# A change to a kernel

A Trainium2 kernel in Tile for eight cores. Each change is traced through the code before it is run; then its result is given, and at the end why.

## The inputs

From the reference program:

~~~python
kernel_name = 'mk_seq_preln_d2_jaxref_r8_393f93'
~~~

The reference program's inputs, by name, type and shape, before any split over the cores:

~~~text
L0_attn_x: bfloat16 [16, 512, 128]
L0_attn_w_dw: bfloat16 [128, 3]
L0_attn_w_pw: bfloat16 [128, 128]
L0_attn_w_qkv: bfloat16 [384, 128]
L0_attn_w_o: bfloat16 [128, 128]
L0_attn_w_gate: bfloat16 [128, 128]
L0_attn_b_gate: bfloat16 [128]
L0_attn_ln_g: bfloat16 [128]
L0_attn_ln_b: bfloat16 [128]
L0_attn_w_moe_gate: bfloat16 [4, 128]
L0_attn_w1: bfloat16 [4, 512, 128]
L0_attn_b1: bfloat16 [4, 512]
L0_attn_w2: bfloat16 [4, 128, 512]
L0_attn_b2: bfloat16 [4, 128]
L0_ffn_gate_w: bfloat16 [8, 128]
L0_ffn_expert_w1: bfloat16 [8, 128, 256]
L0_ffn_expert_w2: bfloat16 [8, 256, 128]
L0_ffn_ln_gamma: bfloat16 [128]
L0_ffn_ln_beta: bfloat16 [128]
L1_attn_Wq: bfloat16 [128, 128]
L1_attn_Wk: bfloat16 [128, 128]
L1_attn_Wv: bfloat16 [128, 128]
L1_ffn_wr: bfloat16 [128, 8]
L1_ffn_br: bfloat16 [8]
L1_ffn_w1: bfloat16 [8, 128, 512]
L1_ffn_b1: bfloat16 [8, 512]
L1_ffn_w2: bfloat16 [8, 512, 128]
L1_ffn_b2: bfloat16 [8, 128]
~~~

## The kernel

This version passes the check below.

~~~python
import numpy as np
from contextlib import ExitStack
from concourse import mybir
BF = mybir.dt.bfloat16
F16 = mybir.dt.float16
F32 = mybir.dt.float32
AF = mybir.ActivationFunctionType
OP = mybir.AluOpType
AX = mybir.AxisListType
D = 128
NB = 2
T = 512
NC = 4
H = 16
CAP = 128
REDO = 128
PTG = (7,)
WARM = 8
ORDER = "a0 w b0 a1 q0 c0 p k M0 M2 b1 q1 d0 M1 M3 c1 d1 l e0 R0 e1 R1 X0 X1 g0 g1 S0 S1 Y0 Y1"
def input_shard_spec():
    return {"L0_attn_x": (("core_a", "core_b", "hbm"), None, None)}
def _consts():
    ca, cb, c32 = {}, {}, {}
    p = np.arange(128)
    ca["ident"] = np.eye(128)
    ca["rot"] = np.zeros((128, 128))
    for i in range(64):
        ca["rot"][2 * i + 1, 2 * i] = -1.0
        ca["rot"][2 * i, 2 * i + 1] = 1.0
    ca["sel0"] = (p[:, None] == 0) * np.ones((1, 128))
    inv = (1.0 / 10000.0 ** (np.arange(0, 8, 2, dtype=np.float32) / np.float32(8))).astype(np.float32)
    theta = (np.arange(T, dtype=np.float32)[None, :] * inv[(p % 8) // 2][:, None]).astype(np.float32)
    cb["cos"] = np.cos(theta.astype(np.float64))
    cb["sin"] = np.sin(theta.astype(np.float64))
    cb["mask64"] = ((p % 64)[:, None] <= np.arange(64)[None, :])
    cb["bd"] = (p[:, None] // 8 == np.arange(144)[None, :] // 9)
    cb["upper"] = (p[:, None] < p[None, :])
    c32["ident32"] = np.eye(128)
    c32["center"] = np.eye(128) - 1.0 / 128.0
    c32["slotp"] = p[:, None] + 128.0 * np.arange(8)[None, :]
    c32["hm"] = ((p % 32)[:, None] // 8 == np.arange(4)[None, :])
    c32["ebase"] = np.broadcast_to(128.0 * np.arange(8)[None, :], (128, 8))
    c32["rev"] = np.broadcast_to(8.0 - np.arange(8)[None, :], (128, 8))
    return ca, cb, c32
def kernel(tc, ins, outs):
    nc = tc.nc
    with ExitStack() as es:
        final = build(tc, ins, es)
        gather(tc, es, final, outs[0])
def gather(tc, es, final, out):
    nc = tc.nc
    pool = es.enter_context(tc.sbuf_pool(name="gat", bufs=1))
    o = out.rearrange("(r b) (p c) d -> b p r c d", b=NB, c=NC)
    every = [pool.tile([128, 8, 2 * D], BF, name=f"every{k}") for k in range(4)]
    with tc.collective(replica_groups=[list(range(8))], shared_outs=[e[:] for e in every], sems=4) as cc:
        for k in range(4):
            cc.remote_dma_broadcast_einops(
                every[k][:], final[k // 2][k % 2][:].rearrange("p c d -> p (c d)"),
                remote_sem=cc.sems[k], repeat="R p f -> S p R f")
        for k in range(4):
            cc.wait_inc(cc.sems[k], 16, acquire=[every[k][:]])
            cs = slice(2 * (k % 2), 2 * (k % 2) + 2)
            for q in range(2):
                nc.sync.dma_start(out=o[k // 2, :, 4 * q:4 * q + 4, cs], in_=every[k][:, 4 * q:4 * q + 4].rearrange("p r (c d) -> p r c d", d=D))
def build(tc, ins, es, dbg=None):
    nc = tc.nc
    V, S, G, P = nc.vector, nc.scalar, nc.gpsimd, nc.tensor
    wp = es.enter_context(tc.sbuf_pool(name="wp", bufs=1))
    ps = es.enter_context(tc.psum_pool(name="ps", bufs=2))
    cur = [0]
    def sm(dt=F32, n=512):
        return ps.tile([128, n], dt, name="sm%d" % cur[0], bufs=4)
    cnt = [0]
    cache = {}
    shared = [None]
    def sb(shape, dt, name):
        if shared[0] is not None:
            key = (shared[0], name, str(dt), tuple(shape))
            if key not in cache:
                cache[key] = wp.tile(shape, dt, name=f"{name}_s{len(cache)}")
            return cache[key]
        cnt[0] += 1
        return wp.tile(shape, dt, name=f"{name}_{cnt[0]}")
    NBUF = {"k1": 9, "k2": 6, "hid": 4, "PT": 1, "m2": 4, "xs": 4, "qm": 1, "state": 1}
    def sh(shape, dt, name):
        return wp.tile(shape, dt, name=name + "_%d" % cur[0], bufs=NBUF[name])
    def k1(shape, dt=F16):
        n = int(np.prod(shape[1:]))
        v = sh([128, 576], dt, "k1")[:, :n]
        if len(shape) == 3:
            v = v.rearrange("p (a b) -> p a b", b=shape[2])
        elif len(shape) == 4:
            v = v.rearrange("p (a b c) -> p a b c", b=shape[2], c=shape[3])
        return v
    def k2(shape):
        t = sh([128, NC, D], F32, "k2")
        return t if len(shape) == 3 else t[:].rearrange("p a b -> p (a b)")
    blk = ExitStack()
    blk.enter_context(tc.block(schedule_with_timeline_sim=True))
    xin = []
    for b in range(NB):
        cur[0] = b
        xin.append(k1([128, NC, D], BF))
    ca, cb, c32 = _consts()
    nhalf = sb([128, 4], F32, "nhalf")
    V.memset(nhalf[:], -0.5)
    def cload(dct, dt, npdt, name):
        offs, n = {}, 0
        for k, v in dct.items():
            offs[k] = (n, v.shape[1])
            n += v.shape[1]
        arr = np.concatenate([np.asarray(v, dtype=np.float64) for v in dct.values()], axis=1).astype(npdt)
        t = sb([128, n], dt, name)
        nc.sync.dma_start(out=t[:], in_=nc.inline_tensor(arr, name=name)[:, :])
        return {k: t[:, o:o + w] for k, (o, w) in offs.items()}
    wnat = sb([128, 7, D], BF, "wnat")
    wdw = sb([128, 3], BF, "wdw")
    rows = sb([14, D], BF, "rows")
    b1n = sb([4, 512], BF, "b1n")
    RB, RG, RE, RR, RB2, RC2 = 0, 512, 640, 768, 776, 1288
    row1 = sb([128, 1288 + 1024], BF, "row1")
    gb1 = sb([128, 512], BF, "gb1")
    e8 = sb([128, 1024], F16, "e8")
    iota = sb([128, 1024], F16, "iota")
    ones = sb([128, 128], F16, "ones")
    frac = sb([128, 1], F16, "frac")
    ld = nc.sync.dma_start
    V.memset(row1[:], 0.0)
    V.memset(ones[:], 1.0)
    V.memset(frac[:], 1.0 / 128.0)
    G.memset(gb1[:], 0.0)
    G.iota(iota[:], pattern=[[1, 1024]], base=0, channel_multiplier=0, allow_small_or_imprecise_dtypes=True)
    G.memset(e8[:], 0.0)
    warm = ps.tile([128, 512], F32, name="sm0", bufs=4)
    for i in range(WARM):
        P.matmul(warm[:], ones[:], frac[:].broadcast_to([128, 512]), start=True, stop=True)
    for b in range(NB):
        ld(out=xin[b][:], in_=ins["L0_attn_x"][b].rearrange("(p c) d -> p c d", c=NC))
    k16 = cload(ca, F16, np.float16, "ca")
    k32 = cload(c32, F32, np.float32, "c32")
    ld(out=wnat[:, 0], in_=ins["L0_attn_w_pw"][:, :])
    ld(out=wdw[:], in_=ins["L0_attn_w_dw"][:, :])
    ld(out=wnat[:, 1:4], in_=ins["L0_attn_w_qkv"].rearrange("(k p) d -> p k d", p=128))
    k16.update(cload(cb, F16, np.float16, "cb"))
    wr = sb([128, 8], BF, "wr")
    ld(out=wr[:], in_=ins["L1_ffn_wr"][:, :])
    ld(out=wnat[:, 4], in_=ins["L0_attn_w_gate"][:, :])
    ld(out=wnat[:, 5], in_=ins["L0_attn_w_o"][:, :])
    ld(out=rows[0:1], in_=ins["L0_attn_ln_g"][:].unsqueeze(0))
    ld(out=rows[1:2], in_=ins["L0_attn_ln_b"][:].unsqueeze(0))
    ld(out=rows[2:6], in_=ins["L0_attn_w_moe_gate"][:, :])
    ld(out=rows[6:14], in_=ins["L0_ffn_gate_w"][:, :])
    ld(out=row1[0:1, RB:RB + 512].rearrange("p (c d) -> p c d", d=D), in_=ins["L0_attn_b_gate"][:].unsqueeze(0).unsqueeze(1).broadcast_to([1, 4, 128]))
    ld(out=b1n[:], in_=ins["L0_attn_b1"][:, :])
    cur[0] = 0
    w1n = sh([128, 4, 512], BF, "hid")
    ld(out=w1n[:], in_=ins["L0_attn_w1"].rearrange("e (p f) d -> p e (f d)", f=4))
    cur[0] = 1
    w2n = sh([128, 4, 512], BF, "hid")
    ld(out=w2n[:], in_=ins["L0_attn_w2"].rearrange("e p f -> p e f"))
    ld(out=row1[0:1, RB2:RB2 + 512], in_=ins["L0_attn_b2"].rearrange("e d -> (e d)").unsqueeze(0))
    ld(out=row1[0:1, RG:RG + 128], in_=ins["L0_ffn_ln_gamma"][:].unsqueeze(0))
    ld(out=row1[0:1, RE:RE + 128], in_=ins["L0_ffn_ln_beta"][:].unsqueeze(0))
    ld(out=row1[0:1, RR:RR + 8], in_=ins["L1_ffn_br"][:].unsqueeze(0))
    fw1 = sb([128, 8, 256], BF, "fw1")
    ld(out=fw1[:], in_=ins["L0_ffn_expert_w1"].rearrange("e p h -> p e h"))
    fw2 = sb([128, 8, 256], BF, "fw2")
    ld(out=fw2[:], in_=ins["L0_ffn_expert_w2"].rearrange("e (p f) d -> p e (f d)", f=2))
    wqk = sb([128, 2, D], BF, "wqk")
    ld(out=wqk[:, 0], in_=ins["L1_attn_Wq"][:, :])
    ld(out=wqk[:, 1], in_=ins["L1_attn_Wk"][:, :])
    ld(out=wnat[:, 6], in_=ins["L1_attn_Wv"][:, :])
    gw1 = sb([128, 8, 512], BF, "gw1")
    ld(out=gw1[:], in_=ins["L1_ffn_w1"].rearrange("e p f -> p e f"))
    gw2 = sb([128, 8, 512], BF, "gw2")
    ld(out=gw2[:], in_=ins["L1_ffn_w2"].rearrange("e (p f) d -> p e (f d)", f=4))
    ld(out=row1[0:1, RC2:RC2 + 1024], in_=ins["L1_ffn_b2"].rearrange("e d -> (e d)").unsqueeze(0))
    ld(out=gb1[0:8], in_=ins["L1_ffn_b1"][:, :])
    ident = k16["ident"]
    ident32 = k32["ident32"]
    eidx = sb([128, 32], F16, "eidx")
    identb = sb([128, 128], BF, "identb")
    sel0 = sb([128, 128], BF, "sel0")
    wdw32 = sb([128, 3], F32, "wdw32")
    wconv = sb([128, 3, D], BF, "wconv")
    def prep_conv():
        V.tensor_copy(out=identb[:], in_=ident)
        V.tensor_copy(out=wdw32[:], in_=wdw[:])
        pt = sm(BF, 1024)
        P.transpose(pt[:, 0:128], wnat[:, 0], identb[:])
        for j in range(3):
            V.tensor_scalar(wconv[:, j], pt[:, 0:128], wdw32[:, j:j + 1], None, op0=OP.mult)
        V.tensor_copy(out=sel0[:], in_=k16["sel0"])
    wT = sb([128, 6, D], BF, "wT")
    colw = sb([128, 32], F32, "colw")
    wmg = sb([128, 4], BF, "wmg")
    def prep_w():
        pt = sm(BF, 1024)
        for i in range(1, 6):
            P.transpose(pt[:, i * 128 - 128:i * 128], wnat[:, i], identb[:])
        S.activation(wT[:, 0:4], pt[:, 0:512].rearrange("p (a b) -> p a b", b=128), AF.Copy)
        S.activation(wT[:, 4], pt[:, 384:512], AF.Copy, scale=-1.0)
        S.activation(wT[:, 5], pt[:, 512:640], AF.Copy, scale=0.5)
    def late_consts():
        V.tensor_copy(out=eidx[:].rearrange("p (c e) -> p c e", e=8), in_=iota[:, 0:8].unsqueeze(1).broadcast_to([128, NC, 8]))
        V.tensor_copy(out=e8[0:8].rearrange("p (e i) -> p e i", i=128), in_=ident[0:8, 0:8].unsqueeze(2).broadcast_to([8, 8, 128]))
    def prep_cols():
        pt = sm(BF, 1024)
        P.transpose(pt[:, 0:14], rows[:], identb[0:14, 0:14])
        for f in range(4):
            P.transpose(pt[:, 16 + 4 * f:20 + 4 * f], b1n[:].rearrange("e (p f) -> e f p", f=4)[:, f], identb[0:4, 0:4])
        V.tensor_copy(out=colw[:, 0:14], in_=pt[:, 0:14])
        V.tensor_copy(out=colw[:, 16:32], in_=pt[:, 16:32])
        V.tensor_copy(out=wmg[:], in_=pt[:, 2:6])
    def ln_stats(src, b, tag):
        st = sb([128, NC, 6], F32, "st" + tag)
        mv = sb([128, NC, 2], F32, "mv" + tag)
        for c in range(NC):
            V.bn_stats(st[:, c], src[:, c])
        for c in range(NC):
            V.bn_aggr(mv[:, c], st[:, c])
        return mv
    def rsqrt(mv, tag, pre=None, eps=1e-5):
        ve = sb([128, NC], F32, "ve" + tag)
        V.tensor_scalar(ve[:], mv[:, :, 1] if pre is None else pre[:], eps, None, op0=OP.add)
        rs = sb([128, NC], F32, "rs" + tag)
        G.tensor_tensor(rs[:], ve[:], nhalf[:], op=OP.pow)
        return rs
    def c4(t):
        return t.rearrange("p (c d) -> p c d", d=128)
    X1, X2, X3, X4 = {}, {}, {}, {}
    st = [dict() for _ in range(NB)]
    junk = sb([128, 4], F16, "junk")
    def stage_a(b):
        s = st[b]
        mv = ln_stats(xin[b], b, "a")
        rs = rsqrt(mv, "a")
        a32 = k2([128, NC, D])
        for c in range(NC):
            V.tensor_scalar(a32[:, c], xin[b][:, c], mv[:, c, 0:1], rs[:, c:c + 1], op0=OP.subtract, op1=OP.mult)
        p = sm()
        for c in range(NC):
            P.transpose(p[:, c * 128:(c + 1) * 128], a32[:, c], ident32)
        if b == 0:
            prep_conv()
        aT = k1([128, 2 + T], F16)
        V.memset(aT[:, 0:2], 0.0)
        S.activation(aT[:, 2:2 + T].rearrange("d (p c) -> d c p", c=NC), c4(p[:]), AF.Copy)
        px = sm()
        P.matmul(px[:], ident, aT[:, 2:2 + T], start=True, stop=False)
        for j in range(3):
            P.matmul(px[:], wconv[:, j], aT[:, j:j + T], start=False, stop=(j == 2))
        x1T = k1([128, 1 + T], F16)
        S.activation(x1T[:, 1:], px[:], AF.Copy)
        V.tensor_copy(out=x1T[:, 0:1], in_=x1T[:, 1:2])
        py = sm()
        for c in range(NC):
            for j in range(3):
                P.matmul(py[:, c * 128:(c + 1) * 128], aT[:, c + j:c + j + 509:4], wconv[:, j], start=(j == 0), stop=(j == 2))
        x1 = k2([128, NC, D])
        V.tensor_tensor(x1[:], a32[:], c4(py[:]), op=OP.add)
        s["x1"], s["x1T"] = x1, x1T
        xx = k2([128, NC, D])
        G.tensor_tensor(xx[:], xin[b][:], x1[:], op=OP.add)
        s["xx"] = xx
    def stage_b(b):
        s = st[b]
        x1T = s["x1T"]
        for nm, wi in (("q", 0), ("k", 1)):
            p = sm()
            P.matmul(p[:], wT[:, wi], x1T[:, 1:], start=True, stop=True)
            r = k1([128, T], F16)
            S.activation(r[:], p[:], AF.Copy)
            u = k1([128, T], F16)
            w = k1([128, T], F16)
            V.tensor_tensor(u[:], r[:], k16["cos"], op=OP.mult)
            V.tensor_tensor(w[:], r[:], k16["sin"], op=OP.mult)
            pr = sm()
            P.matmul(pr[:], ident, u[:], start=True, stop=False)
            P.matmul(pr[:], k16["rot"], w[:], start=False, stop=False)
            P.matmul(pr[:], ones[:], frac[:].broadcast_to([128, 512]), start=False, stop=True)
            e = k2([128, T])
            S.activation(e[:], pr[:], AF.Exp, bias=-1.0)
            phi = k1([128, T], F16)
            V.scalar_tensor_tensor(phi[:], e[:], 1.0, pr[:], op0=OP.min, op1=OP.max)
            s[nm] = phi
        pv = sm()
        for c in range(NC):
            P.matmul(pv[:, c * 128:(c + 1) * 128], x1T[:, 1 + c * 128:1 + (c + 1) * 128], wT[:, 2], start=True, stop=True)
        v9 = []
        for r in range(2):
            v = k1([128, NC, H, 9], F16)
            G.memset(v[:], 0.0)
            sl = slice(64 * r, 64 * r + 64)
            G.memset(v[sl, :, :, 8:9], 1.0)
            S.activation(v[sl, :, :, 0:8], pv[sl].rearrange("p (c h d) -> p c h d", c=NC, d=8), AF.Copy)
            v9.append(v)
        s["v9"] = v9
        pk = sm(F16, 1024)
        for c in range(NC):
            P.transpose(pk[:, c * 128:(c + 1) * 128], s["k"][:, c * 128:(c + 1) * 128], ident)
        kT = k1([128, NC, D], F16)
        S.activation(kT[:], c4(pk[:, :T]), AF.Copy)
        s["kT"] = kT
        qm = sh([128, 8, 4, 64], F16, "qm")
        for j in range(4):
            V.tensor_scalar(qm[:, :, j, :], s["q"][:].rearrange("p (s q) -> p s q", q=64), k32["hm"][:, j:j + 1], None, op0=OP.mult)
        s["qm"] = qm
    w1T = sb([128, 16, D], BF, "w1T")
    w2T = sb([128, 16, D], BF, "w2T")
    def c_state(b):
        s = st[b]
        kT, v9 = s["kT"], s["v9"]
        state = sh([128, 7, 144], F16, "state")
        for g0 in range(0, 7, 3):
            n = min(3, 7 - g0)
            pst = sm()
            for i in range(n):
                sub = g0 + i + 1
                terms = [(c, r) for c in range(NC) for r in range(2) if 2 * c + r < sub]
                for k, (c, r) in enumerate(terms):
                    P.matmul(pst[:, i * 144:(i + 1) * 144], kT[:, c], v9[r][:, c].rearrange("p h m -> p (h m)"),
                             start=(k == 0), stop=(k == len(terms) - 1))
            V.tensor_tensor(state[:, g0:g0 + n], pst[:, :n * 144].rearrange("p (i m) -> p i m", m=144),
                            k16["bd"].unsqueeze(1).broadcast_to([128, n, 144]), op=OP.mult)
        s["state"] = state
        s["at"] = sb([128, NC, D], F16, "at")
    def c_scores(b, half):
            s = st[b]
            qm = s["qm"]
            pm = []
            tiles = [sm() for _ in range(4)]
            for pp in range(2):
                for r in range(2):
                    sub = half * 4 + pp * 2 + r
                    for g in range(4):
                        P.matmul(tiles[g][64 * r:64 * r + 64, pp * 256:pp * 256 + 256],
                                 s["k"][32 * g:32 * g + 32, sub * 64:(sub + 1) * 64],
                                 qm[32 * g:32 * g + 32, sub].rearrange("p j q -> p (j q)"), start=True, stop=True)
            mk = k16["mask64"].unsqueeze(1).broadcast_to([128, 8, 64])
            pm = [None] * 4
            for g in (0, 3, 2, 1):
                m = sh([128, 2, 4, 64], F16, "m2")
                mv = m[:].rearrange("p b c d -> p (b c) d")
                if g % 2 == 0:
                    V.tensor_tensor(mv, tiles[g][:].rearrange("p (a d) -> p a d", d=64), mk, op=OP.mult)
                else:
                    raw = k1([128, 8, 64], F16)
                    S.activation(raw[:], tiles[g][:].rearrange("p (a d) -> p a d", d=64), AF.Copy)
                    (V if g == 1 else G).tensor_tensor(mv, raw[:], mk, op=OP.mult)
                pm[g] = m
            s["pm"] = pm
    def c_out(b, half):
            s = st[b]
            v9, pm, state, at = s["v9"], s["pm"], s["state"], s["at"]
            po = sm()
            av = [None, None]
            for r in range(2):
                sl = slice(64 * r, 64 * r + 64)
                mm = []
                for pp in (1, 0):
                    c = half * 2 + pp
                    sub = 2 * c + r
                    if sub > 0:
                        mm.append((po[sl, pp * 144:pp * 144 + 144], s["q"][:, sub * 64:(sub + 1) * 64], state[:, sub - 1]))
                av[r] = mm
            for g in (0, 2, 1, 3):
                for r in range(2):
                    sl = slice(64 * r, 64 * r + 64)
                    for pp in range(2):
                        for j in range(4):
                            h = 4 * g + j
                            av[r].append((po[sl, pp * 144 + h * 9:pp * 144 + h * 9 + 9], pm[g][:, pp, j], v9[r][:, half * 2 + pp, h]))
            n0 = [len(a) - 32 for a in av]
            for lo in range(-1, 4):
                for r in range(2):
                    part = av[r][:n0[r]] if lo < 0 else av[r][n0[r] + 8 * lo:n0[r] + 8 * lo + 8]
                    for k, (o_, l_, r_) in enumerate(part):
                        P.matmul(o_, l_, r_, start=(lo < 0 and k == 0), stop=(lo == 3 and k == 7))
            pov = po[:, :288].rearrange("p (c h m) -> p c h m", c=2, m=9)
            den = sb([128, 2, H], F32, "den")
            V.tensor_scalar(den[:], pov[:, :, :, 8], 1e-6, None, op0=OP.add)
            V.reciprocal(den[:], den[:])
            V.tensor_tensor(at[:, half * 2:half * 2 + 2].rearrange("p c (h m) -> p c h m", m=8), pov[:, :, :, 0:8],
                            den[:].unsqueeze(3).broadcast_to([128, 2, H, 8]), op=OP.mult)
    def stage_c(b):
        c_state(b)
        for h in range(2):
            c_scores(b, h)
            c_out(b, h)
    def stage_C():
        def go(f, b, *a):
            cur[0] = b
            with nc.named_scope("c%d" % b):
                f(b, *a)
        with tc.manual_schedule(engines={mybir.EngineType.PE}):
            go(c_state, 0)
            prep_moe(0)
            go(c_scores, 0, 0)
            go(c_state, 1)
            prep_moe(1)
            go(c_scores, 1, 0)
            go(c_out, 0, 0)
            prep_moe(2)
            go(c_scores, 0, 1)
            go(c_out, 1, 0)
            prep_moe(3)
            go(c_scores, 1, 1)
            go(c_out, 0, 1)
            go(c_out, 1, 1)
    def stage_q(b):
        s = st[b]
        x1T = s["x1T"]
        pg = sm()
        for c in range(NC):
            o = pg[:, c * 128:(c + 1) * 128]
            P.matmul(o, x1T[:, 1 + c:c + 510:4], wT[:, 3], start=(c == 0), stop=False)
            P.matmul(o, x1T[:, c:c + 509:4], wT[:, 4], start=False, stop=False)
        P.matmul(pg[:], sel0[:], row1[:, RB:RB + 512], start=False, stop=True)
        th = k1([128, NC, D], F16)
        S.activation(th[:], c4(pg[:]), AF.Tanh, scale=0.5)
        s["th"] = th
    def stage_d(b):
        s = st[b]
        th = s["th"]
        p = sm(F16, 1024)
        for c in range(NC):
            P.transpose(p[:, c * 128:(c + 1) * 128], s["at"][:, c], ident)
        atT = k1([128, T], F16)
        S.activation(atT[:], p[:, :T], AF.Copy)
        po = sm()
        for c in range(NC):
            P.matmul(po[:, c * 128:(c + 1) * 128], atT[:, c:c + 509:4], wT[:, 5], start=True, stop=True)
        ga = k2([128, NC, D])
        V.scalar_tensor_tensor(ga[:], th[:], 1.0, c4(po[:]), op0=OP.add, op1=OP.mult)
        x2 = k2([128, NC, D])
        V.tensor_tensor(x2[:], s["x1"][:], ga[:], op=OP.add)
        G.tensor_tensor(s["xx"][:], s["xx"][:], ga[:], op=OP.add)
        mv = ln_stats(x2, b, "d")
        rs = rsqrt(mv, "d")
        z = k1([128, NC, D], F16)
        for c in range(NC):
            V.tensor_scalar(z[:, c], x2[:, c], mv[:, c, 0:1], rs[:, c:c + 1], op0=OP.subtract, op1=OP.mult)
        p = sm(F16, 1024)
        for c in range(NC):
            P.transpose(p[:, c * 128:(c + 1) * 128], z[:, c], ident)
        hT = k1([128, T], F16)
        S.activation(hT[:], p[:, :T], AF.Identity, scale=colw[:, 0:1], bias=colw[:, 1:2])
        s["hT"] = hT
        pw = sm()
        for c in range(NC):
            P.matmul(pw[:, c * 4:c * 4 + 4], hT[:, c * 128:(c + 1) * 128], wmg[:], start=True, stop=True)
        lg = pw[:, :16].rearrange("p (c e) -> p c e", e=4)
        mx = sb([128, NC], F32, "mx")
        V.tensor_reduce(mx[:], lg, axis=AX.X, op=OP.max)
        ex = sb([128, NC, 4], F32, "ex")
        V.tensor_tensor(ex[:], lg, mx[:].unsqueeze(2).broadcast_to([128, NC, 4]), op=OP.subtract)
        gwt = sb([128, NC, 4], F32, "gwt")
        exp_tanh(gwt, ex, [128, NC, 4])
        sm_ = sb([128, NC], F32, "smx")
        V.tensor_reduce(sm_[:], gwt[:], axis=AX.X, op=OP.add)
        V.reciprocal(sm_[:], sm_[:])
        V.tensor_tensor(gwt[:], gwt[:], sm_[:].unsqueeze(2).broadcast_to([128, NC, 4]), op=OP.mult)
        s["gw"] = gwt
    def exp_tanh(out, x, shape):
        t = sb(shape, F32, "tx")
        S.activation(t[:], x[:], AF.Tanh, scale=0.5)
        dn = sb(shape, F32, "dn")
        V.tensor_scalar(dn[:], t[:], -1.0, 1.0, op0=OP.mult, op1=OP.add)
        V.reciprocal(dn[:], dn[:])
        V.scalar_tensor_tensor(out[:], t[:], 1.0, dn[:], op0=OP.add, op1=OP.mult)
    def prep_moe(part):
        src, hf = part // 2, part % 2
        dst = (w1T, w2T)[src]
        p = sm(BF, 1024)
        for i in range(8):
            k = hf * 8 + i
            a = w1n[:, k // 4, (k % 4) * 128:(k % 4) * 128 + 128] if src == 0 else w2n[:, k // 4, k % 4:k % 4 + 509:4]
            P.transpose(p[:, i * 128:(i + 1) * 128], a, identb[:])
        S.activation(dst[:, hf * 8:hf * 8 + 8], p[:].rearrange("p (a b) -> p a b", b=128), AF.Copy)
    def stage_e(b):
        s = st[b]
        hT = s["hT"]
        x = sb([128, NC, D], F32, "X1")
        for e in range(4):
            hid = sh([128, 4, T], F16, "hid")
            for f in range(4):
                p = sm()
                P.matmul(p[:], w1T[:, e * 4 + f], hT[:], start=True, stop=True)
                S.activation(hid[:, f], p[:], AF.Silu, bias=colw[:, 16 + 4 * f + e:17 + 4 * f + e])
            p = sm()
            for c in range(NC):
                for f in range(4):
                    P.matmul(p[:, c * 128:(c + 1) * 128], hid[:, f, c * 128:(c + 1) * 128], w2T[:, e * 4 + f], start=(c == 0 and f == 0), stop=False)
            P.matmul(p[:], sel0[:], row1[:, RB2 + e * 128:RB2 + e * 128 + 128].unsqueeze(1).broadcast_to([128, NC, 128]), start=False, stop=True)
            for c in range(NC):
                V.scalar_tensor_tensor(x[:, c], p[:, c * 128:(c + 1) * 128], s["gw"][:, c, e:e + 1],
                                       s["xx"][:, c] if e == 0 else x[:, c], op0=OP.mult, op1=OP.add)
        X1[b] = x
        if b == NB - 1:
            preload(hid[:, 3, 0:4], AF.Gelu)
    def preload(src, fn):
        S.activation(junk[:], src, fn)
    gwc = sb([128, 2, 8], F32, "gwc")
    gB = sb([128, 264], F32, "gB")
    MT = sb([128, D], F16, "MT")
    wvT = sb([128, D], BF, "wvT")
    def prep_late():
        wr32 = sb([128, 8], F32, "wr32")
        V.tensor_copy(out=wr32[:], in_=wr[:])
        p = sm()
        P.matmul(p[:, 0:8], k32["center"], colw[:, 6:14], start=True, stop=True)
        P.matmul(p[:, 8:16], k32["center"], wr32[:], start=True, stop=True)
        V.tensor_copy(out=gwc[:], in_=p[:, :16].rearrange("p (a e) -> p a e", e=8))
        p = sm()
        P.matmul(p[:, 0:264], sel0[:], row1[:, RG:RG + 264], start=True, stop=True)
        V.tensor_copy(out=gB[:], in_=p[:, :264])
        p = sm()
        P.matmul(p[:, 0:128], wqk[:, 0], wqk[:, 1], start=True, stop=True)
        V.tensor_copy(out=MT[:], in_=p[:, :128])
        p = sm(BF, 1024)
        P.transpose(p[:, :128], wnat[:, 6], identb[:])
        V.tensor_copy(out=wvT[:], in_=p[:, :128])
    def route(b, X, li):
        if shared[0] is None:
            shared[0] = "route%d" % b
            r = route_(b, X, li)
            shared[0] = None
            return r
        return route_(b, X, li)
    def route_(b, X, li):
        s = st[b]
        tg = "r%d" % li
        mv = ln_stats(X, b, tg)
        rs = rsqrt(mv, tg)
        z = k1([128, NC, D], F16)
        p = sm()
        for c in range(NC):
            P.transpose(p[:, c * 128:(c + 1) * 128], X[:, c], ident32)
        XT = k2([128, T])
        S.activation(XT[:], p[:], AF.Copy)
        pl = sm()
        for c in range(NC):
            P.matmul(pl[:, c * 8:(c + 1) * 8], XT[:, c * 128:(c + 1) * 128], gwc[:, li], start=True, stop=True)
        plv = pl[:, :32].rearrange("p (c e) -> p c e", e=8)
        bc = lambda t: t[:].unsqueeze(2).broadcast_to([128, NC, 8])
        kb = lambda n: k32[n].unsqueeze(1).broadcast_to([128, NC, 8])
        key = plv
        if li == 1:
            sd = sb([128, NC], F32, "sd")
            brs = sb([128, NC, 8], F32, "brs")
            V.scalar_tensor_tensor(sd[:], mv[:, :, 1], 1e-5, rs[:], op0=OP.add, op1=OP.mult)
            V.tensor_tensor(brs[:], bc(sd), gB[:, 256:264].unsqueeze(1).broadcast_to([128, NC, 8]), op=OP.mult)
            lg = sb([128, NC, 8], F32, "lg")
            V.tensor_tensor(lg[:], plv, brs[:], op=OP.add)
            key = lg[:]
        nm = sb([128, NC], F32, "nm")
        V.scalar_tensor_tensor(nm[:], mv[:, :, 0], -1.0, rs[:], op0=OP.mult, op1=OP.mult)
        for c in range(NC):
            G.tensor_scalar(z[:, c], X[:, c], rs[:, c:c + 1], nm[:, c:c + 1], op0=OP.mult, op1=OP.add)
        mx = sb([128, NC], F32, "mx")
        V.tensor_reduce(mx[:], key, axis=AX.X, op=OP.max)
        eq = sb([128, NC, 8], F32, "eq")
        V.tensor_tensor(eq[:], key, bc(mx), op=OP.is_ge)
        V.tensor_tensor(eq[:], eq[:], kb("rev"), op=OP.mult)
        mw = sb([128, NC], F32, "mw")
        V.tensor_reduce(mw[:], eq[:], axis=AX.X, op=OP.max)
        oh = sb([128, NC, 8], F16, "oh")
        V.tensor_tensor(oh[:], eq[:], bc(mw), op=OP.is_equal)
        ohf = oh[:].rearrange("p c e -> p (c e)")
        pr = sm()
        P.matmul(pr[:, 0:32], ones[:], eidx[:], start=True, stop=False)
        P.matmul(pr[:, 0:32], k16["upper"], ohf, start=False, stop=False)
        for d in range(1, NC):
            P.matmul(pr[:, d * 8:32], ones[:], ohf[:, 0:32 - d * 8], start=False, stop=(d == NC - 1))
        for d in range(NC):
            P.matmul(pr[:, 32:40], ones[:], ohf[:, d * 8:d * 8 + 8], start=(d == 0), stop=(d == NC - 1))
        rk = sb([128, NC, 8], F32, "rk")
        V.tensor_tensor(rk[:], pr[:, :32].rearrange("p (c e) -> p c e", e=8), oh[:], op=OP.mult)
        slot = sb([128, NC], F32, "slot")
        V.tensor_reduce(slot[:], rk[:], axis=AX.X, op=OP.add)
        s16 = sb([128, NC], F16, "s16")
        G.tensor_copy(out=s16[:], in_=slot[:])
        peak = sb([128, 1], F32, "peak%d" % li)
        V.tensor_reduce(peak[:], pr[:, 32:40], axis=AX.X, op=OP.max)
        s["peak%d" % li] = peak
        s["oh%d" % li] = oh
        sc = None
        if li == 0:
            df = sb([128, NC, 8], F32, "df")
            V.tensor_tensor(df[:], plv, bc(mx), op=OP.subtract)
            G.tensor_tensor(df[:], df[:], bc(rs), op=OP.mult)
            ex = sb([128, NC, 8], F32, "exl")
            exp_tanh(ex, df, [128, NC, 8])
            ssum = sb([128, NC], F32, "ssum")
            V.tensor_reduce(ssum[:], ex[:], axis=AX.X, op=OP.add)
            V.tensor_scalar(ssum[:], ssum[:], 1e-8, 1.0, op0=OP.mult, op1=OP.add)
            sc = sb([128, NC], F32, "sc%d" % b)
            V.scalar_tensor_tensor(sc[:], ssum[:], 1e-5, ssum[:], op0=OP.mult, op1=OP.mult)
        return z, (slot, s16), sc
    def dispatch(z, slot):
        Pm = [sh([128, 2, 1024], F16, "hid") for _ in range(2)]
        slot, s16 = slot
        for c in range(NC):
            V.tensor_scalar(Pm[c // 2][:, c % 2], iota[:], slot[:, c:c + 1], None, op0=OP.is_equal)
        pb = sm()
        for c in range(NC):
            P.matmul(pb[:, c * 128:(c + 1) * 128], s16[:, c:c + 1].broadcast_to([128, 128]), ident, start=True, stop=True)
        sB = k1([128, T], F16)
        S.activation(sB[:], pb[:], AF.Copy)
        px = [sm(), sm()]
        for c in range(NC):
            for hf in range(2):
                P.matmul(px[hf][:], z[:, c], Pm[c // 2][:, c % 2, hf * 512:(hf + 1) * 512], start=(c == 0), stop=(c == NC - 1))
        xs = [sh([128, 512], F16, "xs") for _ in range(2)]
        S.activation(xs[0][:], px[0][:], AF.Copy)
        S.activation(xs[1][:], px[1][:], AF.Copy)
        PT = sh([128, 8, T], F16, "PT")
        for e in range(8):
            (G if e in PTG else V).tensor_scalar(PT[:, e], sB[:], k32["slotp"][:, e:e + 1], None, op0=OP.is_equal)
        return xs, PT
    def expert(xs, w1, w2, nf, bias, pre):
        hid = [sh([128, 2, 1024], F16, "hid") for _ in range(nf // 2)]
        y = [sh([128, 4, D], F16, "xs") for _ in range(2)]
        for hf in range(2):
            es_ = range(4 * hf, 4 * hf + 4)
            for f in range(nf):
                p = sm()
                for e in es_:
                    P.matmul(p[:, (e % 4) * 128:(e % 4 + 1) * 128], w1[:, e, f:f + nf * 127 + 1:nf], xs[e // 4][:, (e % 4) * 128:(e % 4) * 128 + 128], start=(e % 4 == 0 or not bias), stop=not bias)
                if bias:
                    P.matmul(p[:], gb1[:, f:f + nf * 127 + 1:nf], e8[:, hf * 512:(hf + 1) * 512], start=False, stop=True)
                S.activation(hid[f // 2][:, f % 2, hf * 512:(hf + 1) * 512], p[:], AF.Gelu)
        if pre is not None:
            preload(hid[-1][:, 1, 1020:1024], pre)
        for hf in range(2):
            es_ = range(4 * hf, 4 * hf + 4)
            py = sm()
            for e in es_:
                for f in range(nf):
                    P.matmul(py[:, (e % 4) * 128:(e % 4 + 1) * 128], hid[f // 2][:, f % 2, e * 128:(e + 1) * 128], w2[:, e, f * 128:(f + 1) * 128],
                             start=(f == 0 and (e % 4 == 0 or not bias)), stop=(f == nf - 1 and not bias))
            if bias:
                P.matmul(py[:], sel0[:], row1[:, RC2 + hf * 512:RC2 + (hf + 1) * 512], start=False, stop=True)
            pv = py[:].rearrange("p (e d) -> p e d", d=128)
            if hf == 0:
                S.activation(y[0][:], pv, AF.Copy)
            else:
                V.tensor_copy(out=y[1][:], in_=pv)
        return y
    def combine(y, PT):
        po = sm()
        for hf in range(2):
            for c in range(NC):
                for e in range(4 * hf, 4 * hf + 4):
                    P.matmul(po[:, c * 128:(c + 1) * 128], PT[:, e, c * 128:(c + 1) * 128], y[hf][:, e % 4], start=(c == 0 and e == 0), stop=(c == NC - 1 and e == 7))
        return po
    def stage_R(b):
        st[b]["rf"] = route(b, X1[b], 0)
    def stage_X(b):
        z, slot, sc = st[b]["rf"]
        xs, PT = dispatch(z, slot)
        y = expert(xs, fw1, fw2, 2, False, AF.Exp if b == NB - 1 else None)
        po = combine(y, PT)
        norm_out(b, po, sc)
    def norm_out(b, po, sc):
        xb = k2([128, NC, D])
        G.tensor_tensor(xb[:], X1[b][:], gB[:, 128:256].unsqueeze(1).broadcast_to([128, NC, D]), op=OP.add)
        o = k2([128, NC, D])
        mv = ln_stats(c4(po[:]), b, "f")
        ve = sb([128, NC], F32, "vef")
        V.tensor_tensor(ve[:], mv[:, :, 1], sc[:], op=OP.add)
        rs = sb([128, NC], F32, "rsf")
        G.tensor_tensor(rs[:], ve[:], nhalf[:], op=OP.pow)
        x = k2([128, NC, D])
        for c in range(NC):
            V.scalar_tensor_tensor(o[:, c], po[:, c * 128:(c + 1) * 128], mv[:, c, 0:1], gB[:, 0:128], op0=OP.subtract, op1=OP.mult)
        for c in range(NC):
            V.scalar_tensor_tensor(x[:, c], o[:, c], rs[:, c:c + 1], xb[:, c], op0=OP.mult, op1=OP.add)
        X2[b] = x
    def stage_g(b):
        X = X2[b]
        mv = ln_stats(X, b, "g")
        rs = rsqrt(mv, "g")
        z = k1([128, NC, D], F16)
        for c in range(NC):
            V.tensor_scalar(z[:, c], X[:, c], mv[:, c, 0:1], rs[:, c:c + 1], op0=OP.subtract, op1=OP.mult)
        p = sm(F16, 1024)
        for c in range(NC):
            P.transpose(p[:, c * 128:(c + 1) * 128], z[:, c], ident)
        zT = k1([128, T], F16)
        S.activation(zT[:], p[:, :T], AF.Copy)
        pg = sm()
        P.matmul(pg[:], MT[:], zT[:], start=True, stop=True)
        gT = k1([128, T], F16)
        S.activation(gT[:], pg[:], AF.Copy)
        pv = sm()
        for c in range(NC):
            P.matmul(pv[:, c * 128:(c + 1) * 128], zT[:, c * 128:(c + 1) * 128], wvT[:], start=True, stop=True)
        v = k1([128, NC, 132], F16)
        G.memset(v[:, :, 128:129], float(np.sqrt(128.0)))
        S.activation(v[:, :, 0:128], c4(pv[:]), AF.Copy)
        nmx = sb([128, NC], BF, "nmx")
        pr = sh([128, NC, T], F16, "qm")
        for c in range(NC):
            pl = sm()
            P.matmul(pl[:], gT[:, c * 128:(c + 1) * 128], zT[:], start=True, stop=True)
            V.tensor_reduce(nmx[:, c:c + 1], pl[:], axis=AX.X, op=OP.max, negate=True)
        for m in range(NC):
            pl = sm()
            P.matmul(pl[:], zT[:, m * 128:(m + 1) * 128], gT[:], start=True, stop=False)
            for c in range(NC):
                P.matmul(pl[:, c * 128:(c + 1) * 128], nmx[:, c:c + 1].broadcast_to([128, 128]), identb[:], start=False, stop=(c == NC - 1))
            S.activation(pr[:, m], pl[:], AF.Exp)
        if b == NB - 1:
            preload(pr[:, NC - 1, 0:4], AF.Gelu)
        x = k2([128, NC, D])
        sme = sb([128, NC], F32, "sme")
        pav = [sm(), sm()]
        for c in range(NC):
            o = pav[c // 2][:, (c % 2) * 129:(c % 2) * 129 + 129]
            for m in range(NC):
                P.matmul(o, pr[:, m, c * 128:(c + 1) * 128], v[:, m, 0:129], start=(m == 0), stop=(m == NC - 1))
            V.reciprocal(sme[:, c:c + 1], o[:, 128:129])
            V.scalar_tensor_tensor(x[:, c], o[:, 0:128], sme[:, c:c + 1], X[:, c], op0=OP.mult, op1=OP.add)
        X3[b] = x
    def stage_S(b):
        st[b]["rh"] = route(b, X3[b], 1)
    def stage_Y(b):
        z, slot, _ = st[b]["rh"]
        xs, PT = dispatch(z, slot)
        y = expert(xs, gw1, gw2, 4, True, None)
        po = combine(y, PT)
        X4[b] = [sb([128, 2, D], BF, "X4") for _ in range(2)]
        final_add(b, po)
        flag = sb([128, 1], mybir.dt.int32, "flag")
        V.tensor_tensor(flag[:], st[b]["peak0"][:], st[b]["peak1"][:], op=OP.max)
        E = mybir.EngineType
        reg = nc.values_load(flag[0:1, 0:1], engines=(E.PE, E.Activation, E.DVE, E.Pool, E.SP), min_val=0, max_val=T,
                             skip_runtime_bounds_check_because="a count of at most 512 tokens")
        with tc.If(reg > REDO):
            redo(b)
    def final_add(b, po):
        for hf in range(2):
            V.tensor_tensor(X4[b][hf][:], X3[b][:, 2 * hf:2 * hf + 2], c4(po[:])[:, 2 * hf:2 * hf + 2], op=OP.add)
    def rounds(b, X, li, w1, w2, nf, bias):
        z, (slot, _), sc = route(b, X, li)
        oh = st[b]["oh%d" % li]
        t8 = sb([128, NC, 8], F32, "t8")
        base = sb([128, NC], F32, "base")
        rank = sb([128, NC], F32, "rank")
        V.tensor_tensor(t8[:], oh[:], k32["ebase"].unsqueeze(1).broadcast_to([128, NC, 8]), op=OP.mult)
        V.tensor_reduce(base[:], t8[:], axis=AX.X, op=OP.add)
        V.tensor_tensor(rank[:], slot[:], base[:], op=OP.subtract)
        acc = k2([128, NC, D])
        for r in range(T // CAP):
            rr = sb([128, NC], F32, "rr")
            a0 = sb([128, NC], F32, "a0")
            a1 = sb([128, NC], F32, "a1")
            sl = sb([128, NC], F32, "sl")
            s16 = sb([128, NC], F16, "sl16")
            V.tensor_scalar(rr[:], rank[:], -float(CAP * r), None, op0=OP.add)
            V.tensor_scalar(a0[:], rr[:], 0.0, 4096.0, op0=OP.is_lt, op1=OP.mult)
            V.tensor_scalar(a1[:], rr[:], float(CAP), 4096.0, op0=OP.is_ge, op1=OP.mult)
            V.tensor_tensor(sl[:], rr[:], base[:], op=OP.add)
            V.tensor_tensor(a0[:], a0[:], a1[:], op=OP.add)
            V.tensor_tensor(sl[:], sl[:], a0[:], op=OP.max)
            V.tensor_copy(out=s16[:], in_=sl[:])
            xs, PT = dispatch(z, (sl, s16))
            po = combine(expert(xs, w1, w2, nf, bias, None), PT)
            if r == 0:
                V.tensor_copy(out=acc[:], in_=c4(po[:]))
            else:
                V.tensor_tensor(acc[:], acc[:], c4(po[:]), op=OP.add)
        return acc, sc
    def redo(b):
        shared[0] = "redo"
        acc, sc = rounds(b, X1[b], 0, fw1, fw2, 2, False)
        norm_out(b, acc[:].rearrange("p c d -> p (c d)"), sc)
        stage_g(b)
        acc, _ = rounds(b, X3[b], 1, gw1, gw2, 4, True)
        final_add(b, acc[:].rearrange("p c d -> p (c d)"))
        shared[0] = None
    fn = dict(c=stage_c, M=prep_moe, q=stage_q, a=stage_a, b=stage_b, d=stage_d, e=stage_e, R=stage_R, X=stage_X, g=stage_g, S=stage_S, Y=stage_Y)
    pre = dict(C=stage_C, w=prep_w, k=late_consts, l=prep_late, p=prep_cols)
    for it in ORDER.split():
        with nc.named_scope(it):
            if len(it) == 1:
                cur[0] = 0
                pre[it]()
            else:
                cur[0] = int(it[1]) % 2
                fn[it[0]](int(it[1]))
    blk.close()
    return X4
~~~

## The check

Each version is built for the chip and then run in the instruction-level simulator with its race detector on. The run must end, and the outputs must be finite and agree with the reference within bounds. A version can fail by a data race, a semaphore race, a deadlock, NaN or inf, wrong values, a read of memory that it has not written, or a refusal by the build. The simulator fills memory that was never written with NaN and refuses most reads of bytes that still belong to an earlier tile. Tile gives a tile its slot at its first write; tiles of one tag take their slots in the order in which the code first writes them, while other ready work may be reordered; a deadlock over slots is found when the kernel is built.

## Change 1, to the kernel above

~~~diff
--- before.py
+++ after.py
@@ -16,7 +16,7 @@
 REDO = 128
 PTG = (7,)
 WARM = 8
-ORDER = "a0 w b0 a1 q0 c0 p k M0 M2 b1 q1 d0 M1 M3 c1 d1 l e0 R0 e1 R1 X0 X1 g0 g1 S0 S1 Y0 Y1"
+ORDER = "a0 w b0 a1 q0 c0 p k M0 M2 b1 q1 d0 M1 M3 c1 d1 l e0 R0 e1 R1 X0 N0 N1 X1 N2 N3 g0 g1 S0 S1 Y0 Y1"
 def input_shard_spec():
     return {"L0_attn_x": (("core_a", "core_b", "hbm"), None, None)}
 def _consts():
@@ -28,6 +28,9 @@
         ca["rot"][2 * i + 1, 2 * i] = -1.0
         ca["rot"][2 * i, 2 * i + 1] = 1.0
     ca["sel0"] = (p[:, None] == 0) * np.ones((1, 128))
+    cb["shift"] = np.eye(128) - (p[:, None] == 127) * np.ones((1, 128))
+    cb["shift"][:, 127] = 0.0
+    cb["sel127"] = (p[:, None] == 127) * (p[None, :] == 127) * 1.0
     inv = (1.0 / 10000.0 ** (np.arange(0, 8, 2, dtype=np.float32) / np.float32(8))).astype(np.float32)
     theta = (np.arange(T, dtype=np.float32)[None, :] * inv[(p % 8) // 2][:, None]).astype(np.float32)
     cb["cos"] = np.cos(theta.astype(np.float64))
@@ -119,8 +122,6 @@
     b1n = sb([4, 512], BF, "b1n")
     RB, RG, RE, RR, RB2, RC2 = 0, 512, 640, 768, 776, 1288
     row1 = sb([128, 1288 + 1024], BF, "row1")
-    gb1 = sb([128, 512], BF, "gb1")
-    e8 = sb([128, 1024], F16, "e8")
     iota = sb([128, 1024], F16, "iota")
     ones = sb([128, 128], F16, "ones")
     frac = sb([128, 1], F16, "frac")
@@ -128,9 +129,9 @@
     V.memset(row1[:], 0.0)
     V.memset(ones[:], 1.0)
     V.memset(frac[:], 1.0 / 128.0)
-    G.memset(gb1[:], 0.0)
+    cur[0] = 0
+    brow = sh([128, 8, 512], BF, "PT")
     G.iota(iota[:], pattern=[[1, 1024]], base=0, channel_multiplier=0, allow_small_or_imprecise_dtypes=True)
-    G.memset(e8[:], 0.0)
     warm = ps.tile([128, 512], F32, name="sm0", bufs=4)
     for i in range(WARM):
         P.matmul(warm[:], ones[:], frac[:].broadcast_to([128, 512]), start=True, stop=True)
@@ -170,12 +171,11 @@
     ld(out=wqk[:, 0], in_=ins["L1_attn_Wq"][:, :])
     ld(out=wqk[:, 1], in_=ins["L1_attn_Wk"][:, :])
     ld(out=wnat[:, 6], in_=ins["L1_attn_Wv"][:, :])
-    gw1 = sb([128, 8, 512], BF, "gw1")
-    ld(out=gw1[:], in_=ins["L1_ffn_w1"].rearrange("e p f -> p e f"))
+    gw1 = sb([128, 8, 512], F16, "gw1")
+    ld(out=gw1[:].bitcast(BF), in_=ins["L1_ffn_w1"].rearrange("e p f -> p e f"))
     gw2 = sb([128, 8, 512], BF, "gw2")
     ld(out=gw2[:], in_=ins["L1_ffn_w2"].rearrange("e (p f) d -> p e (f d)", f=4))
     ld(out=row1[0:1, RC2:RC2 + 1024], in_=ins["L1_ffn_b2"].rearrange("e d -> (e d)").unsqueeze(0))
-    ld(out=gb1[0:8], in_=ins["L1_ffn_b1"][:, :])
     ident = k16["ident"]
     ident32 = k32["ident32"]
     eidx = sb([128, 32], F16, "eidx")
@@ -203,7 +203,8 @@
         S.activation(wT[:, 5], pt[:, 512:640], AF.Copy, scale=0.5)
     def late_consts():
         V.tensor_copy(out=eidx[:].rearrange("p (c e) -> p c e", e=8), in_=iota[:, 0:8].unsqueeze(1).broadcast_to([128, NC, 8]))
-        V.tensor_copy(out=e8[0:8].rearrange("p (e i) -> p e i", i=128), in_=ident[0:8, 0:8].unsqueeze(2).broadcast_to([8, 8, 128]))
+        G.memset(brow[:], 0.0)
+        ld(out=brow[127:128], in_=ins["L1_ffn_b1"][:, :].unsqueeze(0))
     def prep_cols():
         pt = sm(BF, 1024)
         P.transpose(pt[:, 0:14], rows[:], identb[0:14, 0:14])
@@ -478,6 +479,12 @@
             a = w1n[:, k // 4, (k % 4) * 128:(k % 4) * 128 + 128] if src == 0 else w2n[:, k // 4, k % 4:k % 4 + 509:4]
             P.transpose(p[:, i * 128:(i + 1) * 128], a, identb[:])
         S.activation(dst[:, hf * 8:hf * 8 + 8], p[:].rearrange("p (a b) -> p a b", b=128), AF.Copy)
+    def prep_up(part):
+        for e in (2 * part, 2 * part + 1):
+            p = sm()
+            P.matmul(p[:], k16["shift"], gw1[:, e].bitcast(BF), start=True, stop=False)
+            P.matmul(p[:], k16["sel127"], brow[:, e], start=False, stop=True)
+            S.activation(gw1[:, e], p[:], AF.Copy)
     def stage_e(b):
         s = st[b]
         hT = s["hT"]
@@ -557,7 +564,10 @@
         nm = sb([128, NC], F32, "nm")
         V.scalar_tensor_tensor(nm[:], mv[:, :, 0], -1.0, rs[:], op0=OP.mult, op1=OP.mult)
         for c in range(NC):
-            G.tensor_scalar(z[:, c], X[:, c], rs[:, c:c + 1], nm[:, c:c + 1], op0=OP.mult, op1=OP.add)
+            n = 127 if li == 1 else 128
+            G.tensor_scalar(z[:, c, 0:n], X[:, c, 0:n], rs[:, c:c + 1], nm[:, c:c + 1], op0=OP.mult, op1=OP.add)
+        if li == 1:
+            G.memset(z[:, :, 127:128], 1.0)
         mx = sb([128, NC], F32, "mx")
         V.tensor_reduce(mx[:], key, axis=AX.X, op=OP.max)
         eq = sb([128, NC, 8], F32, "eq")
@@ -627,9 +637,7 @@
             for f in range(nf):
                 p = sm()
                 for e in es_:
-                    P.matmul(p[:, (e % 4) * 128:(e % 4 + 1) * 128], w1[:, e, f:f + nf * 127 + 1:nf], xs[e // 4][:, (e % 4) * 128:(e % 4) * 128 + 128], start=(e % 4 == 0 or not bias), stop=not bias)
-                if bias:
-                    P.matmul(p[:], gb1[:, f:f + nf * 127 + 1:nf], e8[:, hf * 512:(hf + 1) * 512], start=False, stop=True)
+                    P.matmul(p[:, (e % 4) * 128:(e % 4 + 1) * 128], w1[:, e, f:f + nf * 127 + 1:nf], xs[e // 4][:, (e % 4) * 128:(e % 4) * 128 + 128], start=(e % 4 == 0), stop=(e % 4 == 3))
                 S.activation(hid[f // 2][:, f % 2, hf * 512:(hf + 1) * 512], p[:], AF.Gelu)
         if pre is not None:
             preload(hid[-1][:, 1, 1020:1024], pre)
@@ -781,7 +789,7 @@
         acc, _ = rounds(b, X3[b], 1, gw1, gw2, 4, True)
         final_add(b, acc[:].rearrange("p c d -> p (c d)"))
         shared[0] = None
-    fn = dict(c=stage_c, M=prep_moe, q=stage_q, a=stage_a, b=stage_b, d=stage_d, e=stage_e, R=stage_R, X=stage_X, g=stage_g, S=stage_S, Y=stage_Y)
+    fn = dict(N=prep_up, c=stage_c, M=prep_moe, q=stage_q, a=stage_a, b=stage_b, d=stage_d, e=stage_e, R=stage_R, X=stage_X, g=stage_g, S=stage_S, Y=stage_Y)
     pre = dict(C=stage_C, w=prep_w, k=late_consts, l=prep_late, p=prep_cols)
     for it in ORDER.split():
         with nc.named_scope(it):
~~~

### Trace

1. Hunks in order.
 - ORDER gains N0 N1 between X0 and X1, and N2 N3 between X1 and g0.
 - `_consts` adds `shift` and `sel127` (each 128x128) to `cb`.
 - `gb1` and `e8` go, with their memsets, the DMA and the copy.
 - `brow = sh([128, 8, 512], BF, "PT")` is made with `cur[0] = 0`, so its tag is `PT_0` with `NBUF["PT"] = 1`.
 - `gw1` becomes F16, loaded through a BF bitcast.
 - `late_consts` memsets `brow` and DMAs b1 into its partition 127.
 - `prep_up` is new: two `sm()` tiles per call, two matmuls and one activation each.
 - `route_` with li 1 writes z columns 0..126, and 1.0 in column 127.
 - `expert` drops the bias matmul and changes its start/stop flags.
 - `fn` gets N.

2. Algebra of `shift`. It is `np.eye(128)` minus ones in row 127, then column 127 zeroed. With `k16["shift"]` stationary, out[m] = sum over k of shift[k, m] * w[k]. For m = 0 that is w[0] - w[127]; for m = 126, w[126] - w[127]; for m = 127, 0. Then `sel127` has its single 1 at (127, 127), so out[127] = brow[127, e]. The normalized z sums to zero over its 128 features, so z127 = -(z0 + ... + z126), and the sum of z[m] * (w[m] - w[127]) over m < 127 equals z @ w. Row 127 holds b1 and z127 is 1.0, which adds b1. The algebra holds.

3. Is the b1 column order right? `gb1[:, f:f + nf*127+1:nf]` indexed b1 by the same columns as `w1[:, e, f:...:nf]`. Now `brow[127, e, col]` lands in `gw1[127, e, col]`, so the columns agree. Slots without a token get no bias, but no `PT` column selects them in `combine`. This closes.

4. Operands and types. The `gw1` load goes through `.bitcast(BF)`, both types two bytes, so the DMA does not cast. `prep_up` reads F16 stationary against BF moving, the mixture that `x1T` (F16) and `wT` (BF) already form. The output p is [128, 512] F32, one 2 KiB bank. `S.activation(gw1[:, e], p[:], AF.Copy)` reads PSUM and writes SBUF. It overwrites bytes that the first matmul read, but it also reads p, which both matmuls wrote, so it comes after them. `G.memset(z[:, :, 127:128], 1.0)` and the pool tensor_scalar touch SBUF only, and columns 0..126 and 127 together fill z.

5. `expert` flags. Per bank, e%4 == 0 has start and e%4 == 3 has stop. The first matmul clears the written bits of the whole bank, as the Trainium skill's PSUM page states; the other three write disjoint columns whose bits are clear, and so overwrite. For fw1 with nf = 2 each column range is likewise written once. Values are right.

6. Space. `gb1` (1024 bytes) and `e8` (2048 bytes) leave; `cb` gains 256 columns of F16, 512 bytes. `brow` is 8*512*2 = 8192 bytes, equal to PT of 8*512*2. The total shrinks.

7. `brow` content: who writes it? `late_consts`, item k, memsets all of it, then the DMA writes `brow[127:128]`. Both overlap in partition 127 and are writes of one tracked tile, so they are ordered. The first write, at k, gives `brow` the only slot of `PT_0`.

8. Who next takes `PT_0`? `dispatch` makes `PT = sh([128, 8, T], F16, "PT")`. At X0 the loop sets `cur[0] = int("0") % 2 = 0`, so this is tag `PT_0`, first written by `(G if e in PTG else V).tensor_scalar(PT[:, e], ...)`. That write needs the slot, hence the release of `brow`, and the release depends on every accessor of `brow`. Those include `P.matmul(p[:], k16["sel127"], brow[:, e], ...)` for e = 0,1 in N0, 2,3 in N1, 4,5 in N2 and 6,7 in N3, all placed after X0 in the code.

9. Could the N stages simply be issued ahead of X0's PT writes, since other ready work may be reordered? Their inputs (`gw1`, `brow`, constants) are ready early. The question is their PSUM tile. At N0 `cur[0]` is 0, so `p = sm()` has tag `sm0`, bufs 4. Tiles of one tag are first written in code order. X0's `sm0` tiles in order:
 - `pb`
 - `px[0]`, `px[1]`
 - four hidden tiles p in `expert` (hf 0,1 by f 0,1)
 - two `py`
 - `po` in `combine`
 
 N0's first p follows `po`.

10. First write of `po`: `P.matmul(po[:, c*128:...], PT[:, e, ...], y[hf][:, e % 4], ...)` with c = 0, e = 0, which reads `PT[:, 0]`. That needs the PT write, which needs `brow` released, which needs N0's reads of `brow`, each of which goes into a p of `sm0`. For e = 0 the matmul with `shift` is p's first write and must come after `po`'s first write. The cycle is: `po` first write -> `PT[:, 0]` write -> release of `brow` -> `sel127` matmul of N0 -> first write of N0's p -> `po` first write.

11. Does a spare buffer break it? `sm0` has four slots, but the constraint here is order, not count; an empty slot does not let p go ahead of `po`. `PT_0` has one buffer, so PT cannot sit beside `brow`. N2 (`cur` 0, `sm0`) closes the same loop; N1 and N3 use `sm1`, yet even with them done early, N0 and N2 hold `brow`. X1 uses `PT_1` and is not part of it. No reordering dissolves the cycle.

12. Remaining places. `redo(b)` runs in Y0 and Y1, after every N, and finds `gw1` already transformed, consistent with li 1 z; `rounds` with li 0 uses fw1 and an unchanged z. The removed `gb1` and `e8` have no reader left, since the only use was in the deleted `if bias` lines. Nothing there fails.

13. Weighing. Values, types and space hold. The one fault is the slot cycle between `PT_0` and `sm0`, present on every schedule and met as the slots are laid out at build time, before any instruction runs. The forecast is a deadlock found when the kernel is built.

Verdict before the run: it deadlocks (chance of passing: 4 in 100).

### Result

The version deadlocked.

~~~text
concourse.bass_interp.DeadlockException: Deadlock detected!
Tile PT_0_1609 (needed by I-1617, InstTensorScalarPtr from kernel.py::630) is waiting for a slot of tag 'PT_0' (without tag= or offset=, a tile's tag is its name) of pool 'wp' (bufs=1); all of that tag's slots are held by PT_0_116.
If the tiles on a line above must be live at the same time, raise bufs= for their tag or give some of them another tag.
Core 0, ins I-1666, InstMatmult from kernel.py::664 deadlocked waiting for instruction I-1610, InstTensorScalarPtr from kernel.py::630 to complete in instruction I-1666
Core 0, ins I-1667, InstMatmult from kernel.py::664 deadlocked waiting for instruction I-1611, InstTensorScalarPtr from kernel.py::630 to complete in instruction I-1667
Core 0, ins I-1667, InstMatmult from kernel.py::664 deadlocked waiting for instruction I-1666, InstMatmult from kernel.py::664 to start in instruction I-1667
Core 0, ins I-1668, InstMatmult from kernel.py::664 deadlocked waiting for instruction I-1667, InstMatmult from kernel.py::664 to start in instruction I-1668
Core 0, ins I-1671, InstMatmult from kernel.py::664 deadlocked waiting fo
~~~

## Trying a fix

Steps 8 to 11 found it: `PT_0_116` is `brow`, `PT_0_1609` is X0's `PT`, and `kernel.py::664` (I-1666) is `combine` waiting on `kernel.py::630` (I-1610). The message is cut. The ORDER line must put all `brow` readers before X0.

~~~diff
--- before.py
+++ after.py
@@ -17,5 +17,5 @@
 PTG = (7,)
 WARM = 8
-ORDER = "a0 w b0 a1 q0 c0 p k M0 M2 b1 q1 d0 M1 M3 c1 d1 l e0 R0 e1 R1 X0 N0 N1 X1 N2 N3 g0 g1 S0 S1 Y0 Y1"
+ORDER = "a0 w b0 a1 q0 c0 p k M0 M2 b1 q1 d0 M1 M3 c1 d1 l e0 R0 e1 R1 N0 N1 N2 N3 X0 X1 g0 g1 S0 S1 Y0 Y1"
 def input_shard_spec():
     return {"L0_attn_x": (("core_a", "core_b", "hbm"), None, None)}
~~~

The first `sm0` tiles of N0 and N2 now precede `pb` and `po`, and need only `gw1`, `brow` and constants, so `brow` is released without `PT`. No tile is added, so space is unchanged, and `gw1` is first read by `expert` in Y0. The risk is a fault that the deadlock hid, such as the F16 rounding of the folded weights or the ones column in z; the traced algebra makes either unlikely. Chance of passing: 88 in 100.

The patched version passed the check.

The pass confirms that the place of the N stages in ORDER, with `brow` in the single slot of `PT_0`, was the fault, and that `shift`, `sel127` and `brow` can stay. Redo and a chip (the patched version was not run on one) remain unshown. The patch cures the cycle and gives up only the N stages' place after X0. "must put all `brow` readers before X0" is too strong: N1 and N3 use `sm1`. "first read by `expert` in Y0" is false: `prep_up` reads `gw1` earlier.

## Why change 1 failed

The check's stated rule decides the case: tiles of one tag are first written in code order. A reader whose output tile comes later in that order cannot go ahead to free a slot, even when its inputs are ready. Before the change, `gb1` and `e8` had tiles of their own, and each `PT` tag served only the `PT` tiles of `dispatch`, so no reader of an earlier holder stood behind the next one.

On a chip. The build stops while the instructions are being ordered, so no program exists and nothing reaches a chip.

The trace in hindsight. Steps 8 to 11 decided it and hold, and so does the count in step 9. The patched version keeps `shift`, `sel127`, `brow` and the flags, so its pass agrees, in the simulator and on the inputs of the check, with what steps 2 to 5 say of algebra, column order, types and start flags. The overflow path `redo` in step 12 is not shown to have run. The link of the cycle through `sm0` rests on the stated order of first writes, not on a printed message line.

To carry over. When a new buffer borrows a single-slot tag, check that all its readers can run before the next tile of that tag is written. Follow those readers' own output tags too: a shared PSUM tag can put them behind the very work that waits for the slot.
